# A change to a kernel

A Trainium2 kernel in raw Bass. Each change is traced through the code before it is run; then its result is given, and at the end why.

## The inputs

From the reference program:

~~~python
kernel_name = 'mk_gnn_preln_d4_gnn_r16_04ef42'
~~~

The reference program's inputs, by name, type and shape:

~~~text
x: float32 [3125, 64]
src: int32 [100000]
dst: int32 [100000]
edge_attr_64: float32 [100000, 64]
L0_gnn_Wl: float32 [64, 64]
L0_gnn_Wr: float32 [64, 64]
L0_gnn_att: float32 [1, 4, 16]
L0_gnn_W1: float32 [64, 128]
L0_gnn_b1: float32 [64]
L0_gnn_W2: float32 [64, 64]
L0_gnn_b2: float32 [64]
L1_gnn_W1: float32 [192, 64]
L1_gnn_b1: float32 [64]
L1_gnn_W2: float32 [192, 64]
L1_gnn_b2: float32 [64]
L2_gnn_W: float32 [64, 128]
L2_gnn_b: float32 [64]
L3_gnn_W_att: float32 [64, 512]
L3_gnn_att_src: float32 [8, 64]
L3_gnn_att_dst: float32 [8, 64]
L3_gnn_bias_att: float32 [64]
L3_gnn_W1: float32 [64, 128]
L3_gnn_b1: float32 [128]
L3_gnn_W2: float32 [128, 64]
L3_gnn_b2: float32 [64]
L3_gnn_ln1_g: float32 [64]
L3_gnn_ln1_b: float32 [64]
L3_gnn_ln2_g: float32 [64]
L3_gnn_ln2_b: float32 [64]
~~~

## The kernel

This version passes the check below. Parts that the changes do not touch are left out, as marked.

~~~python
import concourse.bass as bass
from concourse import mybir
from contextlib import ExitStack
import numpy as np
N, D, E = 3125, 64, 100000
P = 128
NC = -(-N // P)
NF = N // P
NR = N - NF * P
NP = NC * P
EP = 125
EC = E // EP
GT = 8
NG = E // (GT * P) + NC
NT = NG * GT
assert NG % 4 == 2 and NG <= P
NG0 = 2 * NG
SG = EC // (2 * GT)
HT = GT // 2
SR = NG // 4
ST = EC // (4 * HT) - SR
MID = (NG - 10) // 4
assert MID >= ST + 2 and (SR + ST) * 4 * HT == EC
REC = D + 2
EPS, SLOPE = 1e-5, 0.2
PM, DENC = 256, 448
VA = 5
BIG = 1e30
H0, H3 = 4, 8
LG = 11
SW = 1 << LG
KEYOFF = 13 << 20
KEYINF = (NC << 20) + P
BT = 16
NB = 93
MT = NB * BT
CJ = NC + 3
NFIL = NC * CJ
KP = 80
assert E // P + NC * NC + 3 * NC <= MT
def build(nc, t, out):
    F, I, U, BF = mybir.dt.float32, mybir.dt.int32, mybir.dt.uint32, mybir.dt.bfloat16
    ALU, ACT, AX = mybir.AluOpType, mybir.ActivationFunctionType, mybir.AxisListType.X
    ctx = ExitStack()
    with ctx:
        def sb(name, shape, dt=F):
            return ctx.enter_context(nc.sbuf_tensor(name, shape, dt))
        def ps(name, shape):
            return ctx.enter_context(nc.psum_tensor(name, shape, F))
        def sem(name):
            return ctx.enter_context(nc.semaphore(name))
        rec = nc.dram_tensor("rec_dram", (P * NT, REC), F).ap()
        recv = rec.rearrange("(p t) f -> p t f", p=P)
        slist = nc.dram_tensor("slist_dram", (P * NT, 2), F).ap()
        slv = slist.rearrange("(p t) f -> p t f", p=P)
        tab = [nc.dram_tensor(f"tab{k}_dram", (NP, w), F).ap() for k, w in ((0, D), (1, D + H3))]
        mt = nc.dram_tensor("mt_dram", (NB, P, BT * P), BF).ap()
# ... lines 58 to 70 left out
        jtab = sb("jtab", [1, MT], I)
# ... lines 72 to 75 left out
        arena = sb("arena", [P, 13312])
        arena2 = sb("arena2", [P, 6628])
        def cols(k, dt=F):
            v = arena[0:EP, k * EC:(k + 1) * EC]
            return v if dt == F else v.bitcast(dt)
# ... lines 81 to 84 left out
        slot = [cols(8), cols(9)]
# ... lines 86 to 94 left out
        at = [H3 * D]
        def under_V3(parts, *shape):
            size = int(np.prod(shape))
            at[0] += size
            names = "abc"[:len(shape)]
            return V3f[0:parts, at[0] - size:at[0]].rearrange(f"p ({' '.join(names)}) -> p {' '.join(names)}", **dict(zip(names, shape)))
# ... lines 101 to 113 left out
        G = sb("G", [P, 4, GT, D + H3])
# ... lines 115 to 133 left out
        V0 = sb("V0", [P, 2, GT, H0, D // H0 + 1])
        junk = sb("junk", [P, 2, GT * P], BF)
        ohf_ = oh[:].rearrange("p r t n -> p (r t n)")
        SB_ = [G[:].rearrange("p r t f -> p (r t f)")[:, 0:SW], ohf_[:, 0:SW]]
        bkoh = ohf_.bitcast(BF)[0:EP, :].rearrange("p (q f) -> p q f", q=2)[:, :, 0:2 * KP * NC].rearrange("p q (l c b) -> p q l c b", l=2, b=NC)
        KI = ohf_[:, 0:MT].bitcast(I)
        KI2 = ohf_[:, SW:SW + MT].bitcast(I)
        SL = G[:].rearrange("p r t f -> p (r t f)").bitcast(BF)[:, 0:MT]
        DL = G[:].rearrange("p r t f -> p (r t f)").bitcast(BF)[:, MT:2 * MT]
        mst = ohf_.bitcast(BF)[:, 2 * SW:4 * SW].rearrange("p (q f) -> p q f", q=2)
        Dg = junk[0:NC].rearrange("p q f -> p (q f)").bitcast(F)[:, 0:NFIL]
        kfm_i = arena2[:, 2200:2200 + NFIL].bitcast(I)
        itab = arena2[0:1, 2112:2112 + MT // 4].bitcast(I)
        kfm = arena2[:, 2200:2200 + NFIL]
        mring = ohf_.bitcast(BF).rearrange("p (r t n) -> p r t n", r=4, n=P)
        hsp = V3f.bitcast(BF)[:, 0:NC * 3 * D]
        hspv = hsp.rearrange("p (c k d) -> p c k d", k=3, d=D)
        X = sb("X", [P, NC, D])
        Hn = sb("Hn", [P, NC, D])
        M = sb("M", [P, NC * H3])
        AS = sb("AS", [P, NC, 2 * H3])
        Dn = arena2[:, 0:NC * H3]
        rden, rden0 = (arena2[:, k * NC * H3:(k + 1) * NC * H3].rearrange("p (c h) -> p c h", h=H3) for k in (2, 3))
        b1c0 = sb("b1c0", [D, 1]); b1c3 = sb("b1c3", [2 * D, 1])
        st = sb("st", [P, 4, NC])
        invdeg = sb("invdeg", [P, NC])
        hasin = sb("hasin", [P, NC])
        nbr_r = sb("nbr_r", [P, NC, D])
        deg = sb("deg", [P, NC])
        def area(k, n=1):
            return arena[:, k * NC * D:(k + n) * NC * D]
        GL = area(0).rearrange("p (c d) -> p c d", d=D)
        GR = area(3).rearrange("p (c d) -> p c d", d=D)
        NRT = area(1, 2)[0:D, :]
        CAT = area(4, 2).rearrange("p (c d) -> p c d", d=2 * D)
        T = area(6, 2)
        XC = arena2[:, 3328:3328 + NC * D].rearrange("p (c d) -> p c d", d=D)
        SQ = arena2[:, 3328 + NC * D:3328 + 2 * NC * D].rearrange("p (c d) -> p c d", d=D)
        A0 = arena2[:, 3328 + NC * D:3328 + NC * D + NC * H0 * (D // H0 + 1)]
        T2 = area(4, 2)
        own = {H0: area(4, 2).bitcast(BF)[:, 0:NC * 3 * D], H3: arena2[:, 4 * NC * H3:4 * NC * H3 + NC * 3 * H3 // 2].bitcast(BF)}
        TT = [ohT[:, q].rearrange("p t n -> p (t n)").bitcast(F) for q in range(2)]
        TB3 = arena[:, 0:NC * (D + H3)].rearrange("p (c d) -> p c d", d=D + H3)
        OUTN = XC
        acc3 = arena[:, 0:NC * H3 * D]
        wraw = sb("wraw", [D, 7 * D])
        WT = sb("WT", [P, 5, D])
# ... lines 181 to 189 left out
        acc = ps("acc", [P, 4 * 512])
        accw = ps("accw", [P, 512])
        pu = ps("pu", [P, 512])
        pt = ps("pt", [P, 1024])
        ptb = pt[:, 0:512].bitcast(BF)
        psT = pt[:, 512:1024].bitcast(BF)
        names = """iota sel rcp jdone const keys v cnt tot tcol end gm ct ctab rows blank fill attr0 attr1 recst pd scat0 scat1 sst
            sscat0 sscat1 sscat2 sscat3 rob rld0 rld1 rld2 rld3 roh rmm vl slist x wts wtp wtc lnv lns tsrc tp tc lin ev tb up upc xp
            aoh aohf atr aoht apen aown au asp ast asc abc amx amn amp acr apm ad aw av aag aA
            doh dohf dtr doht dpen down du dsp dst dsc dbc dmx dmn dmp dcr dpm dd dw dv dva dag dA
            dden ddn coh cmm init3
            fac ftp ftc fmm out
            bk bkm pdg pbc srt stp moh mmm mev mo0 mo1 ml0 ml1 ml2 ml3 pix""".split()
        names += [f"{x}{k}{r}" for x in "ad" for k in "jg" for r in range(4)]
        S = {x: sem("s_" + x) for x in names}
        attr_v = t["edge_attr_64"].rearrange("(p j) d -> p j d", p=EP)
        block = ctx.enter_context(nc.Block())
        def ring_slot(a, r):
            slot = (a.r + r * NB) % 4
            return slot, (len(range(slot, r * NB, 4)) + a.turn + 1) * 16
        def pairs(eng, n, body):
            for q in range(2):
                body(0, q, True)
            with eng.Fori(1, n) as i:
                for q in range(2):
                    body(i, q, False)
        class Group:
            def __init__(self, i, t):
                self.g, self.r, self.q, self.turn = i * 4 + t, t % 4, t % 2, i + t // 4
        def after(eng, which, val):
            if not (isinstance(val, int) and val <= 0):
                eng.wait_ge(which, val)
        def quads(eng, n, body, begin=0, end=None):
            if begin == 0:
                for t in range(4):
                    body(Group(0, t))
            turns = n // 4 if end is None else end
            if turns > max(begin, 1):
                with eng.Fori(max(begin, 1), turns) as i:
                    for t in range(4):
                        body(Group(i, t))
            if end is None:
                for t in range(n % 4):
                    body(Group(n // 4, t))
        def pipe(eng, n, step, part=1, between=None, extra=None):
            def at(i, t, all_in=False):
                step(*[Group(i, t + d) if all_in or 0 <= 4 * i + t + d < n else None for d in (2, 1, 0, -1)])
            turns = (n - 2) // 4
# ... lines 238 to 255 left out
        def _(sp):
# ... lines 257 to 287 left out
            def matrices_out(a):
                sp.wait_ge(S["mev"], 2 * a.g + 2)
                sp.dma_start(mt[bass.ds(a.g, 1)].rearrange("o p f -> p (o f)"), mst[:, a.q, :]).then_inc(S[f"mo{a.q}"], 16)
            quads(sp, NB, matrices_out)
            for q in range(2):
                sp.wait_ge(S[f"scat{q}"], SG * 16 * GT)
            def recs(a):
                after(sp, S["rmm"], a.g - 3)
                sp.dma_start(G[:, a.r, :, 0:REC], recv[:, bass.ds(a.g * GT, GT), :]).then_inc(S[f"rld{a.r}"], 16)
            quads(sp, NG, recs)
            def table(k, n, src):
                sp.wait_ge(S["tsrc"], n)
                sp.dma_start(tab[k].rearrange("(c p) d -> p c d", p=P), src).then_inc(S["tb"], 16)
            def stage_gathers(x, n, R0, mid=None):
                def body(a):
                    after(sp, S[f"{x}g{a.r}"], (R0[a.r] + a.turn) * 16 * GT)
                    sp.dma_start(jst[:, a.r, :], jidx[:, bass.ds(a.g * GT, GT)]).then_inc(S[f"{x}j{a.r}"], 16)
                if mid is None:
                    quads(sp, n, body)
                    return
                quads(sp, n, body, 0, mid)
                for r in range(4):
                    sp.wait_ge(S[f"sscat{r}"], (SR + ST) * 16 * HT)
                sp.dma_start(slraw[:], slv).then_inc(S["slist"], 16)
                quads(sp, n, body, mid, mid + 2)
                sp.wait_ge(S["jdone"], 2)
                quads(sp, n, body, mid + 2)
            table(0, 1, GR)
            sp.wait_ge(S["jdone"], 1)
            stage_gathers("a", NG0, (0,) * 4, MID)
            sp.wait_ge(S["aag"], NG0)
            for r in range(3):
                def matrices_in(a):
                    slot, _ = ring_slot(a, r)
                    after(sp, S["cmm"], r * NB + a.g - 3)
                    sp.dma_start(mring[:, slot].rearrange("p t n -> p (t n)"), mt[bass.ds(a.g, 1)].rearrange("o p f -> p (o f)")
                                 ).then_inc(S[f"ml{slot}"], 16)
                quads(sp, NB, matrices_in)
            table(1, 5, TB3)
            stage_gathers("d", NG, (0,) * 4)
            sp.wait_ge(S["xp"], 1)
            sp.dma_start(out[0:NF * P, :].rearrange("(c p) d -> p c d", p=P), OUTN[:, 0:NF, :]).then_inc(S["out"], 16)
            sp.dma_start(out[NF * P:N, :], OUTN[0:NR, NF, :]).then_inc(S["out"], 16)
            sp.wait_ge(S["out"], 32)
        @block.gpsimd
        def _(gp):
            gp.iota(iota_i[:], [[1, P]], base=0, channel_multiplier=0).then_inc(S["iota"], 1)
            gp.iota(pidx_i[:, 7:8], [[0, 1]], base=0, channel_multiplier=1).then_inc(S["pix"], 1)
            gp.iota(kfm_i, [[32, NC], [1, CJ]], base=0, channel_multiplier=0).then_inc(S["pix"], 1)
            gp.memset(ones[:], 1.0).then_inc(S["const"], 1)
            gp.memset(zrow[:], 0.0).then_inc(S["const"], 1)
# ... lines 339 to 358 left out
            gp.wait_ge(S["fill"], 16 * 3)
            def hold(sem_, val, count):
                gp.wait_ge(S["pd"], count)
                gp.wait_ge(sem_, val)
                nc.gpsimd.tensor_tensor(pdum[:, 1:2], pdum[:, 0:1], pdum[:, 0:1], ALU.add).then_inc(S["pd"], 1)
            def scatter_recs(i, q, first):
                hold(S[f"attr{q}"], (i + 1) * 16, i * 4 + 2 * q + 1)
                hold(S["recst"], (2 * i + q + 1) * 3, i * 4 + 2 * q + 2)
                for k in range(GT):
                    gp.indirect_dma_start(rec[:, :], bass.IndirectOffsetOnAxis(ap=rowst[:, q, k:k + 1], axis=0),
                                          recst[:, q, k, :], None).then_inc(S[f"scat{q}"], 16)
            pairs(gp, SG, scatter_recs)
            def scatter_s(g, r, count):
                hold(S["sst"], (g + 1) * 3, count)
                for k in range(HT):
                    gp.indirect_dma_start(slist[:, :], bass.IndirectOffsetOnAxis(ap=rowst[:, r, k:k + 1], axis=0),
                                          sst[:, r, k, :], None).then_inc(S[f"sscat{r}"], 16)
            quads(gp, 4 * SR, lambda a: scatter_s(a.g, a.r, SG * 4 + 1 + a.g))
            held = [SG * 4 + 4 * SR + 1]
            def gather(x, n, R0, k, wd, freed, scatters=0):
                gp.wait_ge(S["tb"], 16 * (k + 1))
                def rows(a, base, per):
                    at = base + a.g * per
                    hold(S[f"{x}j{a.r}"], (R0[a.r] + a.turn + 1) * 16, at)
                    which, val = freed(a)
                    if isinstance(val, int) and val <= 0:
                        which, val = S[f"{x}j{a.r}"], 16
                    hold(which, val, at + 1)
                    for j in range(GT):
                        gp.indirect_dma_start(G[:, a.r, j, 0:wd], None, tab[k][:, :],
                                              bass.IndirectOffsetOnAxis(ap=jst[:, a.r, j:j + 1], axis=0)).then_inc(S[f"{x}g{a.r}"], 16)
                def rows_and_scatter(a):
                    rows(a, held[0], 3)
                    scatter_s(a.g + 4 * SR, a.r, held[0] + a.g * 3 + 2)
                if scatters:
                    quads(gp, n, rows_and_scatter, 0, scatters)
                    held[0] += 4 * scatters
                quads(gp, n, lambda a: rows(a, held[0], 2), scatters)
                held[0] += 2 * n
            gather("a", NG0, (0,) * 4, 0, D, lambda a: (S["av"], a.g - 3), ST)
            gather("d", NG, (0,) * 4, 1, D + H3, lambda a: (S["dag"], a.g - 3))
        @block.scalar
        def _(act):
            A = nc.scalar
            act.wait_ge(S["wtp"], 1)
            A.copy(WT[0:D, :, :], pt[0:D, 0:5 * D].rearrange("p (k d) -> p k d", d=D)).then_inc(S["wtc"], 1)
            for k in (2, 4):
                A.copy(WT[D:2 * D, k, :], pt[D:2 * D, k * D:(k + 1) * D]).then_inc(S["wtc"], 1)
            ntc, nln = [0], [0]
            def transposed(K, dst=None):
                for b in range(-(-NC // 4)):
                    m = min(4, NC - 4 * b) * P
                    act.wait_ge(S["tp"], ntc[0] + 1)
                    bank = (ntc[0] % 2) * 512
                    A.copy((T if dst is None else dst)[0:K, b * 512:b * 512 + m], pt[0:K, bank:bank + m]).then_inc(S["tc"], 1)
                    ntc[0] += 1
            def sqrt_():
                nln[0] += 1
                act.wait_ge(S["lnv"], nln[0])
                A.activation(st[:, 2, :], st[:, 1, :], ACT.Sqrt).then_inc(S["lns"], 1)
            def ff_up(n0, func, K, b1):
                for g in range(8):
                    act.wait_ge(S["up"], n0 + g + 1)
                    A.activation(T2[0:K, g * 400:(g + 1) * 400], (pu, accw)[g % 2][0:K, 0:400], func, bias=b1[:]).then_inc(S["upc"], 1)
            sqrt_()
            transposed(D)
            act.wait_ge(S["rows"], 2)
            def stage(i, q, first):
                c = bass.ds((i * 2 + q) * GT, GT)
                if not first:
                    act.wait_ge(S[f"scat{q}"], i * 16 * GT)
                nc.scalar.dma_start(recst[:, q, :, 0:D], attr_v[:, c, :]).then_inc(S[f"attr{q}"], 16)
                nc.scalar.copy(recst[:, q, :, D:D + 1], idf[1][:, c].unsqueeze(2)).then_inc(S["recst"], 1)
                nc.scalar.copy(recst[:, q, :, D + 1:D + 2], lof[0][:, c].unsqueeze(2)).then_inc(S["recst"], 1)
                nc.scalar.copy(rowst[:, q, :], rowidx[0][:, c]).then_inc(S["recst"], 1)
# ... lines 434 to 436 left out
            def stage_s(s, r, turn):
                c = bass.ds(s * HT, HT)
                after(act, S[f"sscat{r}"], turn * 16 * HT)
                nc.scalar.copy(sst[:, r, :, 0:1], idf[0][:, c].unsqueeze(2)).then_inc(S["sst"], 1)
                nc.scalar.copy(sst[:, r, :, 1:2], lof[1][:, c].unsqueeze(2)).then_inc(S["sst"], 1)
                nc.scalar.copy(rowst[:, r, 0:HT], rowidx[1][:, c]).then_inc(S["sst"], 1)
            def rec_oh(a):
                act.wait_ge(S["roh"], a.g + 1)
                after(act, S["rmm"], a.g - 1)
                nc.scalar.copy(ohb[:, a.q], oh[:, a.r]).then_inc(S["rob"], 1)
            def rec_oh_and_stage(a):
                rec_oh(a)
                stage_s(a.g, a.r, a.turn)
# ... lines 450 to 454 left out
                def rescale(b):
                    act.wait_ge(S[x + "mn"], 3 * b.g + 2)
                    after(act, S[x + "A"], 2 * (b.g - 1))
                    A.activation(cr[:, b.q, 0:H], cr[:, b.q, 0:H], ACT.Exp).then_inc(S[x + "cr"], 1)
                def step(z, a, b, c):
                    def weighted(k):
                        for h in range(H):
                            last = A.activation(V3[:, k, h, :], G[:, c.r, k, 0:D], ACT.Copy,
                                                scale=w[:, c.q, k * H + h:k * H + h + 1])
                        last.then_inc(S[x + "va"], 1)
# ... lines 465 to 521 left out
        def _(v):
            V = nc.vector
            n = [0]
            def link(ins):
                n[0] += 1
                ins.then_inc(S["v"], 1)
                v.wait_ge(S["v"], n[0])
# ... lines 529 to 544 left out
            with v.Fori(0, NC) as b:
                bs = iota[0:EP, bass.ds(b, 1)]
                for l in range(2):
                    V.tensor_scalar(mask[l], bkf[l], bs, 0.0, ALU.is_equal, ALU.add,
                                    accum_out=cnt[l][:, bass.ds(b, 1)]).then_inc(S["cnt"], 1)
                v.wait_ge(S["cnt"], b * 2 + 2)
            v.wait_ge(S["tot"], 1)
# ... lines 552 to 564 left out
            v.wait_ge(S["ct"], 1)
            V.tensor_scalar(ctab[:, :], acc[0:1, 0:2 * NG], float(NC - 1), None, ALU.min).then_inc(S["ctab"], 1)
            with v.Fori(0, NC) as b:
                bs = iota[0:EP, bass.ds(b, 1)]
# ... lines 569 to 571 left out
                for l in range(2):
                    V.tensor_tensor_scan(pos[l], sone, mask[l], off[l][:, bass.ds(b, 1)], ALU.mult, ALU.add).then_inc(S["vl"], 1)
                v.wait_ge(S["vl"], b * 7 + 4)
                V.memset(vdum[:, 0:1], 0.0).then_inc(S["vl"], 1)
                for l in range(2):
                    V.copy_predicated(slot[l], mask[l].bitcast(U), pos[l]).then_inc(S["vl"], 1)
                v.wait_ge(S["vl"], b * 7 + 7)
            for l in range(2):
# ... lines 580 to 584 left out
                link(V.scalar_tensor_tensor(slot[l], pos[0], float(NT), pos[1], ALU.mult, ALU.add))
                V.tensor_copy(rowidx[l][:], slot[l]).then_inc(S["rows"], 1)
            def bucket_ones(i, q, first):
                c = bass.ds((i * 2 + q) * KP, KP)
                if not first:
                    v.wait_ge(S["bkm"], i * 2 + q - 1)
                for l in range(2):
                    V.tensor_tensor(bkoh[:, q, l], iota[0:EP, 0:NC].unsqueeze(1).to_broadcast([EP, KP, NC]),
                                    bkf[l][:, c].unsqueeze(2).to_broadcast([EP, KP, NC]), ALU.is_equal).then_inc(S["bk"], 1)
            pairs(v, EC // (2 * KP), bucket_ones)
            link(V.memset(SB_[0], float(KEYINF - KEYOFF)))
# ... lines 596 to 599 left out
            link(V.tensor_tensor(keys, keys, lof[1], ALU.add))
            v.wait_ge(S["pix"], 2)
            link(V.tensor_copy(kcol[:], pidx_i[:, 7:8]))
            for q in range(7):
# ... lines 604 to 606 left out
            link(V.tensor_scalar(kfm, kfm_i, float(1 << 15), float(-(NC << 20)), ALU.mult, ALU.add))
            v.wait_ge(S["bkm"], EC // KP)
            count = pu[0:NC, 160:160 + NC]
            tiles, ti, need = pads[:, 0:NC], pads[:, 32:32 + NC], pads[:, 64:64 + CJ]
# ... lines 611 to 627 left out
            def norm(dst, src, g=None, b=None):
                link(V.tensor_reduce(st[:, 0, :], src, AX, ALU.add))
                link(V.tensor_scalar(st[:, 0, :], st[:, 0, :], 1.0 / D, None, ALU.mult))
                link(V.tensor_tensor(XC, src, st[:, 0, :].unsqueeze(2).to_broadcast([P, NC, D]), ALU.subtract))
                link(V.tensor_tensor(SQ, XC, XC, ALU.mult))
                link(V.tensor_reduce(st[:, 1, :], SQ, AX, ALU.add))
                V.tensor_scalar(st[:, 1, :], st[:, 1, :], 1.0 / D, EPS, ALU.mult, ALU.add).then_inc(S["lnv"], 1)
                nln[0] += 1
                v.wait_ge(S["lns"], nln[0])
                link(V.reciprocal(st[:, 3, :], st[:, 2, :]))
                link(V.tensor_tensor(XC, XC, st[:, 3, :].unsqueeze(2).to_broadcast([P, NC, D]), ALU.mult))
                if g is None:
                    link(V.tensor_scalar(dst, XC, 0.0, None, ALU.max))
                else:
                    link(V.tensor_tensor(XC, XC, lnb[:, g, :].unsqueeze(1).to_broadcast([P, NC, D]), ALU.mult))
                    link(V.tensor_tensor(dst, XC, lnb[:, b, :].unsqueeze(1).to_broadcast([P, NC, D]), ALU.add))
# ... lines 644 to 649 left out
            def parts_of(rows, H, width):
                p = [own[H].rearrange("p (c k d) -> p c k d", k=3, d=width)[:, :, k, :] for k in range(3)]
                left = SQ[:, :, 0:width]
                link(V.tensor_copy(p[0], rows))
                link(V.tensor_tensor(left, rows, p[0], ALU.subtract))
                link(V.tensor_copy(p[1], left))
                link(V.tensor_tensor(p[2], left, p[1], ALU.subtract))
# ... lines 657 to 674 left out
                def halves(buf, lo, step):
                    if size is None:
                        return buf.rearrange("p (g k d) -> p g k d", k=2, d=dist)[:, :, lo, :]
                    both = buf.rearrange("p (o r g k d) -> p o r g k d", r=2, g=size // (2 * dist), k=2, d=dist)
                    return [both[:, :, r, :, lo if r == 0 or not step else 1 - lo, :] for r in range(2)]
# ... lines 680 to 691 left out
            def signed(k):
                buf = SB_[at[0]]
                link(V.tensor_scalar(buf, buf, sgn[:, k - LG:k - LG + 1], None, ALU.mult))
# ... lines 695 to 720 left out
            V.memset(vdum[:, 0:1], 0.0).then_inc(S["srt"], 1)
            v.wait_ge(S["stp"], 4 * turned[0] + 4)
            link(V.tensor_copy(KI.rearrange("p (g b) -> p b g", b=BT), acc[:, :].rearrange("p (b g) -> p b g", g=P)[:, :, 0:NB]))
            link(V.tensor_scalar(KI2, KI, 255, None, ALU.bitwise_and))
# ... lines 725 to 732 left out
            def matrix_ones(u, q):
                after(v, S["mmm"], u - 1)
                for o, lo in ((ohT, SL), (ohb, DL)):
                    V.tensor_tensor(o[:, q], iotab[:].unsqueeze(1).to_broadcast([P, GT, P]),
                                    lo[:, bass.ds(u * GT, GT)].unsqueeze(2).to_broadcast([P, GT, P]), ALU.is_equal).then_inc(S["moh"], 1)
            def matrix_kept(u, q, slot, uses):
                v.wait_ge(S["mmm"], u + 1)
                after(v, S[f"mo{slot}"], uses * 16)
                V.tensor_copy(mst[:, slot, q * GT * P:(q + 1) * GT * P], acc[:, q * GT * P:(q + 1) * GT * P]).then_inc(S["mev"], 1)
            def matrices(a):
                matrix_ones(a.g * 2, 0)
                if not (isinstance(a.g, int) and a.g == 0):
                    matrix_kept(a.g * 2 - 1, 1, 1 - a.q, (a.turn - a.r // 4) * 2 + a.r // 2 - 1 if a.q else a.turn * 2 + a.r // 2 - 1)
                matrix_ones(a.g * 2 + 1, 1)
                matrix_kept(a.g * 2, 0, a.q, a.turn * 2 + a.r // 2)
            quads(v, NB, matrices)
            matrix_kept(2 * NB - 1, 1, (NB - 1) % 2, (NB - 1) // 2)
            for q in range(2):
                v.wait_ge(S[f"mo{q}"], 16 * len(range(q, NB, 2)))
            def rec_tiles(a):
                v.wait_ge(S[f"rld{a.r}"], (a.turn + 1) * 16)
                c = bass.ds(a.g * GT, GT)
                V.tensor_copy(jidx[:, c].unsqueeze(2), G[:, a.r, :, D:D + 1]).then_inc(S["rcp"], 1)
                V.tensor_copy(iloc[:, c].unsqueeze(2), G[:, a.r, :, D + 1:REC]).then_inc(S["rcp"], 1)
                after(v, S["rmm"], a.g - 3)
                V.tensor_tensor(oh[:, a.r], iota1.unsqueeze(1).to_broadcast([P, GT, P]),
                                G[:, a.r, :, D + 1:REC].to_broadcast([P, GT, P]), ALU.is_equal).then_inc(S["roh"], 1)
# ... lines 760 to 766 left out
            deg_b = invdeg[:].unsqueeze(2).to_broadcast([P, NC, D])
            V.tensor_tensor(nbr_r[:], nbr_r[:], deg_b, ALU.mult).then_inc(S["ev"], 1)
            V.memset(vdum[:, 0:1], 0.0).then_inc(S["jdone"], 1)
            def second_list():
                v.wait_ge(S["slist"], 16)
                link(V.tensor_copy(iloc[:, NT:2 * NT], slraw[:, :, 1]))
                link(V.tensor_copy(jidx[:, NT:2 * NT], slraw[:, :, 0]))
                V.memset(vdum[:, 3:4], 0.0).then_inc(S["jdone"], 1)
            def chunk_of(g):
                return nc.values_load(ctab[0:1, bass.ds(g, 1)], engines=[mybir.EngineType.DVE], min_val=0, max_val=NC - 1,
                                      skip_runtime_bounds_check_because="the table is capped at the last chunk")
            def onehots(o, which, a):
                V.tensor_tensor(o, iotab[:].unsqueeze(1).to_broadcast([P, GT, P]),
                                iloc[:, bass.ds(a.g * GT, GT)].unsqueeze(2).to_broadcast([P, GT, P]),
                                ALU.is_equal).then_inc(which, 1)
            def attention(x, n, H):
                HD = D // H0 + 1 if H == H0 else D
# ... lines 784 to 804 left out
                def step(z, a, b, c):
                    def maxima(heads):
                        for h in heads:
                            v.wait_ge(S[x + "bc"], H * b.g + h + 1)
                            after(v, S[x + "mx"], H * b.g + h - 1)
                            V.memset(vdum[:, 1 + h % 2:2 + h % 2], 0.0)
                            V.tensor_tensor_reduce(out=junk[:, h % 2], in0=pen[:, b.q].rearrange("p t n -> p (t n)"),
                                                   in1=acc[:, (h % 2) * 1024:(h % 2) * 1024 + 1024], scale=1.0, scalar=-BIG,
                                                   op0=ALU.add, op1=ALU.max, accum_out=mx[:, b.q, h:h + 1]).then_inc(S[x + "mx"], 1)
                    def add_up():
                        cc = chunk_of(c.g)
                        v.wait_ge(S[x + "ag"], c.g + 1)
                        v.wait_ge(S[x + "cr"], c.g + 1)
                        at = 2 * c.g
                        after(v, S[x + "A"], at)
                        so = Asum[:, bass.ds(cc * (H * HD), H * HD)]
                        V.tensor_tensor(so.rearrange("p (h d) -> p h d", h=H), so.rearrange("p (h d) -> p h d", h=H),
                                        cr[:, c.q, 0:H].unsqueeze(2).to_broadcast([P, H, HD]), ALU.mult).then_inc(S[x + "A"], 1)
                        v.wait_ge(S[x + "A"], at + 1)
                        V.tensor_tensor(so, so, accw[:, 0:H * HD], ALU.add).then_inc(S[x + "A"], 1)
                    def add_weights():
                        dn = Dn[:, bass.ds(chunk_of(c.g) * H, H)]
                        v.wait_ge(S["dden"], c.g + 1)
                        v.wait_ge(S[x + "cr"], c.g + 1)
                        after(v, S["ddn"], 2 * c.g)
                        V.tensor_tensor(dn, dn, cr[:, c.q, 0:H], ALU.mult).then_inc(S["ddn"], 1)
                        v.wait_ge(S["ddn"], 2 * c.g + 1)
                        V.tensor_tensor(dn, dn, pu[:, DENC:DENC + H], ALU.add).then_inc(S["ddn"], 1)
# ... lines 833 to 858 left out
                    if a:
# ... lines 860 to 863 left out
                        if H == H0:
# ... lines 865 to 870 left out
                            after(v, S[x + "d"], 3 * (a.g - 1))
                            V.tensor_reduce(s_a, work[:].rearrange("p t (h d) -> p (t h) d", h=H0), AX, ALU.add).then_inc(S[x + "u"], 1)
                        else:
                            after(v, S[x + "d"], 3 * (a.g - 1))
# ... lines 875 to 884 left out
                        V.tensor_copy(p3[0], s3).then_inc(S[x + "sp"], 1)
                        v.wait_ge(S[x + "sp"], 4 * a.g + 1)
                        V.tensor_tensor(r3, s3, p3[0], ALU.subtract).then_inc(S[x + "sp"], 1)
                        V.tensor_tensor(p3[1], s3, p3[0], ALU.subtract).then_inc(S[x + "sp"], 1)
                        v.wait_ge(S[x + "sp"], 4 * a.g + 3)
                        V.tensor_tensor(p3[2], r3, p3[1], ALU.subtract).then_inc(S[x + "sp"], 1)
# ... lines 891 to 897 left out
                    if b:
# ... lines 899 to 902 left out
                        pm = (accw if H == H0 else pu)[:, PM:PM + 3 * wd].rearrange("p (t k h) -> p t h k", k=3, h=H)
                        V.tensor_reduce(mne[:, 0:wd].rearrange("p (t h) -> p t h", h=H), pm, AX, ALU.add).then_inc(S[x + "d"], 1)
                        v.wait_ge(S[x + "d"], 3 * b.g + 1)
                        V.tensor_tensor(w_b, sc[:, b.q, 0:wd], mne[:, 0:wd], ALU.subtract).then_inc(S[x + "d"], 1)
# ... lines 907 to 930 left out
            n[0] += 1
            V.tensor_copy(CAT[:, :, D:2 * D], Hn[:]).then_inc(S["ev"], 1)
            v.wait_ge(S["lin"], 3)
            link(V.tensor_tensor(X[:], X[:], acc_n, ALU.add))
            def split_rows():
                link(V.tensor_copy(hspv[:, :, 0, :], Hn[:]))
                link(V.tensor_tensor(SQ, Hn[:], hspv[:, :, 0, :], ALU.subtract))
                link(V.tensor_copy(hspv[:, :, 1, :], SQ))
                V.tensor_tensor(hspv[:, :, 2, :], SQ, hspv[:, :, 1, :], ALU.subtract).then_inc(S["tsrc"], 1)
            norm(Hn[:], X[:])
            split_rows()
            for r in range(3):
                v.wait_ge(S["cmm"], (r + 1) * NB)
                link(V.tensor_copy(CAT[:, :, 0:D], Hn[:]))
                link(V.tensor_tensor(CAT[:, :, D:2 * D], acc_n, deg_b, ALU.mult))
                if r == 2:
                    link(V.tensor_tensor(CAT[:, :, D:2 * D], CAT[:, :, D:2 * D], Hn[:], ALU.subtract))
                V.memset(vdum[:, 0:1], 0.0).then_inc(S["ev"], 1)
                v.wait_ge(S["lin"], 4 + r)
                if r == 0:
                    link(V.tensor_scalar(Hn[:], acc_n, 0.0, None, ALU.max))
                    split_rows()
                    continue
                if r == 1:
                    link(V.tensor_scalar(XC, acc_n, 0.0, None, ALU.max))
                else:
                    link(V.tensor_tensor(XC, acc_n, hasin[:].unsqueeze(2).to_broadcast([P, NC, D]), ALU.mult))
# ... lines 958 to 994 left out
        def _(pe):
# ... lines 996 to 1010 left out
            def bucket_count(i, q, first):
                pe.wait_ge(S["bk"], 4 * i + 2 * q + 2)
                for k in range(KP):
                    last = nc.tensor.matmul(pu[0:NC, 160:160 + NC], bkoh[:, q, 0, k, :], bkoh[:, q, 1, k, :],
                                            start=first and q == 0 and k == 0, stop=True, skip_group_check=True)
                last.then_inc(S["bkm"], 1)
            pairs(pe, EC // (2 * KP), bucket_count)
            pe.wait_ge(S["wts"], 16 * 31)
# ... lines 1019 to 1025 left out
            def transposes(src, K):
                for b in range(-(-NC // 4)):
                    if ntp[0] >= 2:
                        pe.wait_ge(S["tc"], ntp[0] - 1)
                    bank = (ntp[0] % 2) * 512
                    for j in range(min(4, NC - 4 * b)):
                        last = nc.tensor.transpose(pt[0:K, bank + j * P:bank + (j + 1) * P], src[:, 4 * b + j, :], ident[:])
                    last.then_inc(S["tp"], 1)
                    ntp[0] += 1
            def product(parts, width, bk=None):
                pe.wait_ge(S["tc"], ntp[0])
                for c in range(NC):
                    o = acc[:, c * width:(c + 1) * width]
                    for n, (TL, K, R) in enumerate(parts):
                        last = nc.tensor.matmul(o, TL[0:K, c * P:(c + 1) * P], R, start=n == 0, stop=n == len(parts) - 1 and bk is None)
                    if bk is not None:
                        last = nc.tensor.matmul(o, ones[0:1, :], bias[:, bk, :], start=False, stop=True)
                last.then_inc(S["lin"], 1)
            def hidden(W, K, n0):
                pe.wait_ge(S["tc"], ntp[0])
                for g in range(8):
                    if g >= 2:
                        pe.wait_ge(S["upc"], n0 + g - 1)
                    nc.tensor.matmul((pu, accw)[g % 2][0:W.shape[1], 0:400], W, T[0:K, g * 400:(g + 1) * 400],
                                     start=True, stop=True).then_inc(S["up"], 1)
                pe.wait_ge(S["upc"], n0 + 8)
            def zero_acc():
                for k in range(4):
                    nc.tensor.matmul(acc[:, k * 512:(k + 1) * 512], zrow[0:1, 0:P], zrow[0:1, :], start=True, stop=True,
                                     skip_group_check=True)
                zero_accw()
            def zero_accw():
                nc.tensor.matmul(accw[:, :], zrow[0:1, 0:P], zrow[0:1, :], start=True, stop=True, skip_group_check=True)
# ... lines 1059 to 1065 left out
            def chunk_of(g):
                return nc.values_load(ctab[0:1, bass.ds(g, 1)], engines=[mybir.EngineType.PE], min_val=0, max_val=NC - 1,
                                      skip_runtime_bounds_check_because="the table is capped at the last chunk")
            pe.wait_ge(S["pdg"], 1)
            for h in range(2):
                last = nc.tensor.matmul(pt[:, h * 512:h * 512 + NFIL // 2], ones[0:NC, :], Dg[:, h * NFIL // 2:(h + 1) * NFIL // 2],
                                        start=True, stop=True)
            last.then_inc(S["pbc"], 1)
            at = 0
            for k in range(15):
                pe.wait_ge(S["srt"], k + 1)
                if k % 2 == 0:
                    at = (at + (LG * (LG + 1) // 2 if k == 0 else 1 + LG)) % 2
                else:
                    at = (at + 1 + (k + 1) // 2) % 2
                for b in range(16):
                    last = nc.tensor.transpose(acc[:, b * P:(b + 1) * P], SB_[at][:, b * P:(b + 1) * P], ident[:])
                    if b % 4 == 3:
                        last.then_inc(S["stp"], 1)
            def matrix_mm(a):
                for q in range(2):
                    u = a.g * 2 + q
                    pe.wait_ge(S["moh"], u * 2 + 2)
                    after(pe, S["mev"], u - 1)
                    for k in range(GT):
                        last = nc.tensor.matmul(acc[:, (q * GT + k) * P:(q * GT + k + 1) * P], ohT[:, q, k, :], ohb[:, q, k, :],
                                                start=True, stop=True)
                    last.then_inc(S["mmm"], 1)
            quads(pe, NB, matrix_mm)
            pe.wait_ge(S["mev"], 2 * NB)
            zero_acc()
            def rec_mm(a):
                chunk = chunk_of(a.g)
                pe.wait_ge(S["rob"], a.g + 1)
                pe.wait_ge(S["roh"], a.g + 1)
                o, od = acc[:, bass.ds(chunk * D, D)], accw[:, bass.ds(chunk, 1)]
                for k in range(GT):
                    nc.tensor.matmul(o, oh[:, a.r, k, :], G[:, a.r, k, 0:D], start=False, stop=True, skip_group_check=True)
                    last = nc.tensor.matmul(od, ohb[:, a.q, k, :], onesb[:], start=False, stop=True, skip_group_check=True)
                last.then_inc(S["rmm"], 1)
            quads(pe, NG, rec_mm)
            def attention(x, n, H, width):
                sel = sel0 if H == H0 else sel3
                HD = D // H0 + 1 if H == H0 else D
                pmb = accw if H == H0 else pu
                def step(z, a, b, c):
                    def spread(h):
                        after(pe, S[x + "mx"], H * b.g + h - 1)
                        for j in range(2):
                            last = nc.tensor.matmul(acc[:, (h % 2) * 1024 + j * 512:(h % 2) * 1024 + j * 512 + 512], sel[:, h, :],
                                                    sT[0:3 * H, b.q, j * 512:(j + 1) * 512], start=True, stop=True)
                        last.then_inc(S[x + "bc"], 1)
                    def own_rows():
                        at = chunk_of(a.g) * (3 * width)
                        pe.wait_ge(S[x + "oht"], a.g + 1)
                        after(pe, S[x + "u"], (4 if H == H0 else 2) * (a.g - 1) + 1)
                        for k in range(GT):
                            for j in range(3):
                                last = nc.tensor.matmul(pu[:, k * width:(k + 1) * width], ohT[:, a.q, k, :],
                                                        own[H][:, bass.ds(at + j * width, width)], start=j == 0, stop=j == 2)
                        last.then_inc(S[x + "own"], 1)
                    def parts_transposed():
                        pe.wait_ge(S[x + "sp"], 4 * (a.g + 1))
                        after(pe, S[x + "sc"], a.g)
                        pa = part[:, a.q].rearrange("p t k h -> p (t k h)")
                        for k in range(GT):
                            last = nc.tensor.transpose(psT[0:3 * H, k * P:(k + 1) * P], pa[:, k * 3 * H:(k + 1) * 3 * H], identb[:])
                        last.then_inc(S[x + "st"], 1)
                    def gathered(k):
                        if H == H0:
                            left = V0[:, c.q, k].rearrange("p h e -> p (h e)")
                        else:
                            left = V3[:, k].rearrange("p h d -> p (h d)")
                            if k < GT - VA:
                                pe.wait_ge(S[x + "v"], (GT - VA) * c.g + k + 1)
                            else:
                                pe.wait_ge(S[x + "va"], VA * c.g + k - (GT - VA) + 1)
                        m = nc.tensor.matmul(accw[:, 0:H * HD], oh[:, c.r, k, :], left, start=k == 0, stop=k == GT - 1)
                        if k == GT - 1:
                            m.then_inc(S[x + "ag"], 1)
# ... lines 1146 to 1193 left out
                        parts_transposed()
                pipe(pe, n, step)
            pe.wait_ge(S["ev"], 3)
            pe.wait_ge(S["jdone"], 1)
            pe.wait_ge(S["sel"], 8)
            attention("a", NG0, H0, D)
            pe.wait_ge(S["ev"], 4)
            transposes(CAT, 2 * D)
            hidden(WT[:, 2, :], 2 * D, 0)
            product([(T2, D, WT[0:D, 3, :])], D, 0)
            for r in range(3):
                pe.wait_ge(S["tsrc"], 2 + r)
                zero_acc()
                def mean_mm(a):
                    slot, landed = ring_slot(a, r)
                    pe.wait_ge(S[f"ml{slot}"], landed)
                    for g in range(BT // 4):
                        chunk = nc.values_load(itab[0:1, bass.ds(a.g * (BT // 4) + g, 1)], engines=[mybir.EngineType.PE], min_val=0, max_val=NC - 1,
                                               skip_runtime_bounds_check_because="the table is capped at the last chunk")
                        o = acc[:, bass.ds(chunk * D, D)]
                        for k in range(4):
                            rows = nc.values_load(jtab[0:1, bass.ds(a.g * BT + g * 4 + k, 1)], engines=[mybir.EngineType.PE], min_val=0,
                                                  max_val=NC - 1, skip_runtime_bounds_check_because="the table is capped at the last chunk")
                            for m in range(3):
                                last = nc.tensor.matmul(o, mring[:, slot, g * 4 + k, :], hsp[:, bass.ds(rows * (3 * D) + m * D, D)],
                                                        start=False, stop=True, skip_group_check=True)
                    last.then_inc(S["cmm"], 1)
                quads(pe, NB, mean_mm)
                pe.wait_ge(S["ev"], 5 + r)
                transposes(CAT, 2 * D)
                if r == 0:
                    transposes(nbr_r[:], D)
                if r < 2:
                    product([(T, 2 * D, W1a[:, r, :]), (NRT, D, W1b[:, r, :])], D, 1 + r)
                else:
                    product([(T, 2 * D, WT[:, 4, :])], D, 3)
            pe.wait_ge(S["ev"], 8)
            transposes(Hn[:], D)
            product([(T, D, Asd[:].rearrange("p s h -> p (s h)"))], 2 * H3)
# ... lines 1233 to 1254 left out
_INS = ['x', 'src', 'dst', 'edge_attr_64', 'L0_gnn_Wl', 'L0_gnn_Wr', 'L0_gnn_att', 'L0_gnn_W1', 'L0_gnn_b1', 'L0_gnn_W2', 'L0_gnn_b2',
# ... lines 1256 to 1258 left out
def kernel(**inputs):
# ... lines 1260 to 1265 left out
    for name in _INS:
        a = _np.ascontiguousarray(inputs[name])
        arrays[f"in_{name}_dram"] = a
        args[name] = nc.dram_tensor(f"in_{name}_dram", a.shape, _mybir.dt.from_np(a.dtype), kind="ExternalInput").ap()
    out = nc.dram_tensor("out_0_dram", (N, D), _mybir.dt.float32, kind="ExternalOutput").ap()
# ... lines 1271 to 1274 left out
~~~

## The check

Each version is built for the chip and then run in the instruction-level simulator with its race detector on. The run must end, and the outputs must be finite and agree with the reference within bounds. A version can fail by a data race, a semaphore race, a deadlock, NaN or inf, wrong values, a read of memory that it has not written, or a refusal by the build. The simulator fills memory that was never written with NaN and refuses most reads of bytes that still belong to an earlier tile.

## Change 1, to the kernel above

~~~diff
--- before.py
+++ after.py
@@ -143,7 +143,7 @@
         mst = ohf_.bitcast(BF)[:, 2 * SW:4 * SW].rearrange("p (q f) -> p q f", q=2)
         Dg = junk[0:NC].rearrange("p q f -> p (q f)").bitcast(F)[:, 0:NFIL]
         kfm_i = arena2[:, 2200:2200 + NFIL].bitcast(I)
-        itab = arena2[0:1, 2112:2112 + MT // 4].bitcast(I)
+        itab = arena[0:1, 12800:12800 + MT // 4].bitcast(I)
         kfm = arena2[:, 2200:2200 + NFIL]
         mring = ohf_.bitcast(BF).rearrange("p (r t n) -> p r t n", r=4, n=P)
         hsp = V3f.bitcast(BF)[:, 0:NC * 3 * D]
@@ -164,7 +164,8 @@
             return arena[:, k * NC * D:(k + n) * NC * D]
         GL = area(0).rearrange("p (c d) -> p c d", d=D)
         GR = area(3).rearrange("p (c d) -> p c d", d=D)
-        NRT = area(1, 2)[0:D, :]
+        NRT = arena2[0:D, 0:2 * NC * D]
+        SUM3 = area(0, 3)
         CAT = area(4, 2).rearrange("p (c d) -> p c d", d=2 * D)
         T = area(6, 2)
         XC = arena2[:, 3328:3328 + NC * D].rearrange("p (c d) -> p c d", d=D)
@@ -199,7 +200,7 @@
             doh dohf dtr doht dpen down du dsp dst dsc dbc dmx dmn dmp dcr dpm dd dw dv dva dag dA
             dden ddn coh cmm init3
             fac ftp ftc fmm out
-            bk bkm pdg pbc srt stp moh mmm mev mo0 mo1 ml0 ml1 ml2 ml3 pix""".split()
+            cadd bk bkm pdg pbc srt stp moh mmm mev mo0 mo1 ml0 ml1 ml2 ml3 pix""".split()
         names += [f"{x}{k}{r}" for x in "ad" for k in "jg" for r in range(4)]
         S = {x: sem("s_" + x) for x in names}
         attr_v = t["edge_attr_64"].rearrange("(p j) d -> p j d", p=EP)
@@ -219,6 +220,9 @@
         def after(eng, which, val):
             if not (isinstance(val, int) and val <= 0):
                 eng.wait_ge(which, val)
+        def group_sum(a, g):
+            at = (a.q * 2 + g // 2) * 512 + (g % 2) * 3 * D
+            return acc[:, at:at + 3 * D]
         def quads(eng, n, body, begin=0, end=None):
             if begin == 0:
                 for t in range(4):
@@ -319,7 +323,7 @@
             for r in range(3):
                 def matrices_in(a):
                     slot, _ = ring_slot(a, r)
-                    after(sp, S["cmm"], r * NB + a.g - 3)
+                    after(sp, S["cmm"], (r * NB + a.g - 3) * (BT // 4))
                     sp.dma_start(mring[:, slot].rearrange("p t n -> p (t n)"), mt[bass.ds(a.g, 1)].rearrange("o p f -> p (o f)")
                                  ).then_inc(S[f"ml{slot}"], 16)
                 quads(sp, NB, matrices_in)
@@ -379,22 +383,20 @@
                 gp.wait_ge(S["tb"], 16 * (k + 1))
                 def rows(a, base, per):
                     at = base + a.g * per
+                    which, val = freed(a)
+                    after(gp, which, val)
                     hold(S[f"{x}j{a.r}"], (R0[a.r] + a.turn + 1) * 16, at)
-                    which, val = freed(a)
-                    if isinstance(val, int) and val <= 0:
-                        which, val = S[f"{x}j{a.r}"], 16
-                    hold(which, val, at + 1)
                     for j in range(GT):
                         gp.indirect_dma_start(G[:, a.r, j, 0:wd], None, tab[k][:, :],
                                               bass.IndirectOffsetOnAxis(ap=jst[:, a.r, j:j + 1], axis=0)).then_inc(S[f"{x}g{a.r}"], 16)
                 def rows_and_scatter(a):
-                    rows(a, held[0], 3)
-                    scatter_s(a.g + 4 * SR, a.r, held[0] + a.g * 3 + 2)
+                    rows(a, held[0], 2)
+                    scatter_s(a.g + 4 * SR, a.r, held[0] + a.g * 2 + 1)
                 if scatters:
                     quads(gp, n, rows_and_scatter, 0, scatters)
                     held[0] += 4 * scatters
-                quads(gp, n, lambda a: rows(a, held[0], 2), scatters)
-                held[0] += 2 * n
+                quads(gp, n, lambda a: rows(a, held[0], 1), scatters)
+                held[0] += n
             gather("a", NG0, (0,) * 4, 0, D, lambda a: (S["av"], a.g - 3), ST)
             gather("d", NG, (0,) * 4, 1, D + H3, lambda a: (S["dag"], a.g - 3))
         @block.scalar
@@ -940,9 +942,22 @@
             norm(Hn[:], X[:])
             split_rows()
             for r in range(3):
-                v.wait_ge(S["cmm"], (r + 1) * NB)
+                link(V.memset(SUM3, 0.0))
+                def add_group(a):
+                    chunks = nc.values_load_multi_w_load_instructions(
+                        itab[0:1, bass.ds(a.g * (BT // 4), BT // 4)], engines=[mybir.EngineType.DVE], min_val=0, max_val=NC - 1,
+                        skip_runtime_bounds_check_because="the table is capped at the last chunk")[1]
+                    for g in range(BT // 4):
+                        done = (r * NB + a.g) * (BT // 4) + g
+                        o = SUM3[:, bass.ds(chunks[g] * (3 * D), 3 * D)]
+                        v.wait_ge(S["cmm"], done + 1)
+                        after(v, S["cadd"], done)
+                        V.tensor_tensor(o, o, group_sum(a, g), ALU.add).then_inc(S["cadd"], 1)
+                quads(v, NB, add_group)
+                v.wait_ge(S["cadd"], (r + 1) * NB * (BT // 4))
                 link(V.tensor_copy(CAT[:, :, 0:D], Hn[:]))
-                link(V.tensor_tensor(CAT[:, :, D:2 * D], acc_n, deg_b, ALU.mult))
+                link(V.tensor_reduce(XC, SUM3.rearrange("p (c k d) -> p c d k", k=3, d=D), AX, ALU.add))
+                link(V.tensor_tensor(CAT[:, :, D:2 * D], XC, deg_b, ALU.mult))
                 if r == 2:
                     link(V.tensor_tensor(CAT[:, :, D:2 * D], CAT[:, :, D:2 * D], Hn[:], ALU.subtract))
                 V.memset(vdum[:, 0:1], 0.0).then_inc(S["ev"], 1)
@@ -1203,21 +1218,19 @@
             product([(T2, D, WT[0:D, 3, :])], D, 0)
             for r in range(3):
                 pe.wait_ge(S["tsrc"], 2 + r)
-                zero_acc()
                 def mean_mm(a):
                     slot, landed = ring_slot(a, r)
                     pe.wait_ge(S[f"ml{slot}"], landed)
                     for g in range(BT // 4):
-                        chunk = nc.values_load(itab[0:1, bass.ds(a.g * (BT // 4) + g, 1)], engines=[mybir.EngineType.PE], min_val=0, max_val=NC - 1,
-                                               skip_runtime_bounds_check_because="the table is capped at the last chunk")
-                        o = acc[:, bass.ds(chunk * D, D)]
+                        done = (r * NB + a.g) * (BT // 4) + g
+                        rows = nc.values_load_multi_w_load_instructions(
+                            jtab[0:1, bass.ds(a.g * BT + g * 4, 4)], engines=[mybir.EngineType.PE], min_val=0, max_val=NC - 1,
+                            skip_runtime_bounds_check_because="the table is capped at the last chunk")[1]
+                        after(pe, S["cadd"], done - 7)
                         for k in range(4):
-                            rows = nc.values_load(jtab[0:1, bass.ds(a.g * BT + g * 4 + k, 1)], engines=[mybir.EngineType.PE], min_val=0,
-                                                  max_val=NC - 1, skip_runtime_bounds_check_because="the table is capped at the last chunk")
-                            for m in range(3):
-                                last = nc.tensor.matmul(o, mring[:, slot, g * 4 + k, :], hsp[:, bass.ds(rows * (3 * D) + m * D, D)],
-                                                        start=False, stop=True, skip_group_check=True)
-                    last.then_inc(S["cmm"], 1)
+                            last = nc.tensor.matmul(group_sum(a, g), mring[:, slot, g * 4 + k, :], hsp[:, bass.ds(rows[k] * (3 * D), 3 * D)],
+                                                    start=k == 0, stop=k == 3, skip_group_check=True)
+                        last.then_inc(S["cmm"], 1)
                 quads(pe, NB, mean_mm)
                 pe.wait_ge(S["ev"], 5 + r)
                 transposes(CAT, 2 * D)
~~~

### Trace

1. Hunks in order.
- `itab` moves from `arena2` 2112 to `arena[0:1, 12800:13172]`.
- `NRT` moves to `arena2[0:D, 0:3200]`; new `SUM3 = area(0, 3)`, `arena` columns 0..4799.
- New semaphore `cadd`.
- `group_sum(a, g)`: 192 columns of `acc` at `(a.q*2 + g//2)*512 + (g%2)*192`.
- SP's `cmm` wait is scaled by 4.
- GpSimd `rows`: one `hold` in place of two, a plain `after` on `freed`, new `pd` counts.
- VectorE: memset of `SUM3`, `add_group` reads PSUM and adds, `tensor_reduce` into `XC`.
- PE: `zero_acc()` removed, four matmuls per group with start/stop, wait on `cadd`, one `cmm` per group.

2. Space. `area(6, 2)` ends at 8*1600 = 12800, so `itab` starts after `T` and ends at 13172, inside 13312. `NRT` ends at 3200, below `XC` at 3328, and covers the old `itab` and `kfm`, which belong to the sort phase. It also covers `Dn`, `rden`, `rden0` (columns 0..799) and `own[H3]` (800..1099). The writers and readers of `rden`, `rden0` and `itab` are left out. `SUM3` covers `GL`, the old `NRT` and `GR` = `area(3)`. `GR` is stored by `table(0, 1, GR)`; GpSimd waits `tb >= 16` before the "a" gathers, which feed the attention that precedes the memset. `CAT` begins at 6400, clear of `SUM3`.

3. GpSimd counts. Does each `hold` still wait for exactly the previous one? In the scatter part, group g holds at `held+2g` and `held+2g+1`, over g = 0..4*ST-1. The next count is `held+8*ST`. After `held += 4*ST` the plain part starts at g = 4*ST with `at = held_old + 4*ST + 4*ST`, which matches. After `held += n` the value is `held_old + 4*ST + n`, the `pd` count after the holds issued, and gather "d" starts there. The wait on `av` or `dag` stays, as `after(gp, which, val)` ahead of the hold, skipped for g = 0..3 where `a.g - 3 <= 0`. The counts are continuous.

4. SP and `cmm`. PE now adds 4 per batch. Slot reuse for batch n = r*93+g needs batch n-4 finished, that is `cmm >= (n-3)*4`, which is the new wait. For r=0, g=4 it is 4; for r=1, g=0 it is 360, batches 0..89 done, and slot (0+93)%4 = 1 was last used by batch 89. The ring is closed by that wait.

5. Accumulation flags. Groups g=0 and g=1 share bank `2q`, columns 0..191 and 192..383; g=2 and g=3 share bank `2q+1`. The Trainium skill, PSUM — Partial Sum Buffer, says a `first_mm` matmul clears the written-bits of the whole bank, not the data. Group 0 finishes its four matmuls before group 1's `start`, so its sum is kept, and each group overwrites on k=0. Dropping `zero_acc()` costs no value, and it held no waits. 384 columns fit the 512 of a bank.

6. Region reuse. Batch n+2 has the same q within a round, so group `done` reuses the region of `done-8`. `after(pe, S["cadd"], done - 7)` needs `cadd >= done-7`, meaning adds 0..done-8 complete. For done=8 it waits 1, add 0. The same bytes are protected within a round. Across rounds: batch 92 has q=0 and r=1 batch 0 has q=0, done=372 waits only 365, but `pe.wait_ge(S["ev"], 5 + r)` follows `v.wait_ge(S["cadd"], 372)`, and `tsrc` comes after VectorE's `acc_n` read. That boundary holds.

7. Is the bank, not only the bytes, kept to one engine? First trip, r=0, batch 0:
- PE writes group 0 into `acc[:, 0:192]`, bank 0, all 128 partitions; `last.then_inc(S["cmm"], 1)` gives 1.
- PE goes on to g=1, done=1: `after(pe, S["cadd"], -6)` emits nothing. Four matmuls write `acc[:, 192:384]`, bank 0.
- VectorE passes `v.wait_ge(S["cmm"], done + 1)` at 1 and reads `group_sum(a, 0)` = `acc[:, 0:192]`, bank 0.
Nothing makes PE's group 1 wait for add 0, and nothing makes add 0 wait for `cmm >= 2`. Middle trip, batch 46: done=184 and 185 share bank 0; PE's group 185 waits `cadd >= 178`, while add 184 waits `cmm >= 185`. Last trip, r=2, batch 92: done=1114 and 1115 share bank 1, PE waits only 1108. A second overlap: PE's group 8 (bank 0, columns 0..191) waits `cadd >= 1`, while add 1 reads bank 0, columns 192..383, unordered against it. The Trainium skill, PSUM — Partial Sum Buffer, states that a TensorE write and a VectorE read on one bank and quadrant collide even at disjoint columns, and that the guard must be by bank and quadrant. This is raw Bass and no drain or barrier is written here, so only the written waits order these two accesses. The access pair is unordered on every schedule, from the first batch: a PSUM bank conflict.

8. VectorE operands. `tensor_tensor(o, o, group_sum)` has one PSUM input and an fp32 SBUF output, which is legal. Consecutive adds to the same chunk are ordered by `after(v, S["cadd"], done)`; the memset is linked before add 0. For r=1, done=372 waits 372, already reached. The largest offset is 24*192+192 = 4800, the end of `SUM3`. The reduce view `p c d k` sums the three parts into `XC` of shape [P, 25, 64]; `XC` is rewritten later only after the linked multiply.

9. Deadlock. PE group d needs add d-8, add d needs PE group d, SP batch n needs PE batch n-4. Every chain points to a lower index, so no cycle forms. `cadd` and `cmm` each have one incrementing engine and reach 1116.

10. Build. One more semaphore is small against the 256 on the core, of which some are reserved. `values_load_multi_w_load_instructions` is new on PE and DVE; the Trainium skill does not say what it allows, and no verdict rests on it. The `hsp` slice ends at 24*192+192 = 4800, its length, and 192 moving columns are under 512.

11. Weighing. The counts in steps 3, 4, 6 and 9 close. The overlaps of `NRT` with `rden0` and the new `itab` place depend on lines left out and stay only possible. The fault that follows from printed lines is step 7: PE's matmuls for group 1 and VectorE's read of group 0 meet in bank `2q` with no wait between them, on the first batch of the first round and on every later batch. The forecast is a data race by PSUM bank conflict, unless the build refuses the new load call first.

Verdict before the run: it fails with a data race (chance of passing: 17 in 100).

### Result

The version failed with a data race.

~~~text
PsumBankConflict: PSUM bank conflict (core 0): DVE READ(acc) and the earlier PE WRITE(acc) both use PSUM bank 0, partitions 0-31, and nothing orders them: the earlier instruction is PE instruction #20282 and engine DVE is only synchronized with PE instructions through #20278.
Prior Instruction I-12784 :  PE Matmult out=[dt.float32@acc_set+192:[[2048, 128], [1, 192]]] in=[dt.bfloat16@V3_set:R[PE_tmp_12782][[8192, 128], [1, 192]], dt.bfloat16@oh_set+896:[[8192, 128], [1, 128]]] start_tensor_calc=False stop_tensor_calc=True tile_size=(128, 128) tile_position=(0, 0)  update:S[s_cmm]++1
Current Instruction I-6904 : DVE TensorTensor out=[dt.float32@arena_set:R[DVE_tmp_6909][[13312, 128], [1, 192]]] in=[dt.float32@arena_set:R[DVE_tmp_6909][[13312, 128], [1, 192]], dt.float32@acc_set:[[2048, 128], [1, 192]]] op=AluOpType.add  update:S[s_cadd]++1
~~~

## Trying a fix

Step 7 found it. PE #20282 is group 1's last matmul, at `acc` offset 192 in bank 0; the DVE add reads offset 0 and is ordered only through #20278, group 0's last. A repair must give each group outstanding its own bank and guard that bank's reuse.

~~~diff
--- before.py
+++ after.py
@@ -222,5 +222,5 @@
                 eng.wait_ge(which, val)
         def group_sum(a, g):
-            at = (a.q * 2 + g // 2) * 512 + (g % 2) * 3 * D
+            at = g * 512
             return acc[:, at:at + 3 * D]
         def quads(eng, n, body, begin=0, end=None):
@@ -1227,5 +1227,5 @@
                             jtab[0:1, bass.ds(a.g * BT + g * 4, 4)], engines=[mybir.EngineType.PE], min_val=0, max_val=NC - 1,
                             skip_runtime_bounds_check_because="the table is capped at the last chunk")[1]
-                        after(pe, S["cadd"], done - 7)
+                        after(pe, S["cadd"], done - 3)
                         for k in range(4):
                             last = nc.tensor.matmul(group_sum(a, g), mring[:, slot, g * 4 + k, :], hsp[:, bass.ds(rows[k] * (3 * D), 3 * D)],
~~~

Group `done` now fills bank `done % 4`, last read by add `done - 4`, and `cadd >= done - 3` covers that add. The next writer, `done + 4`, waits for add `done`, so both directions close. Each `start` clears only its own bank. Waits still point to lower indices, so no deadlock appears. The remaining risk is a fault hidden later, above all in `arena2` under the moved `NRT`, whose neighbours rest on left-out lines. Chance of passing: 85 in 100.

The patched version passed the check.

The run confirms that one bank per group and `done - 3` remove the conflict; the patched version was not run on a chip. The patch cures the fault and gives up the eight-group lead for four; `a` in `group_sum(a, g)` is left unused. The sentence "A repair must give each group outstanding its own bank" is too strong: waits that keep both engines off a shared bank would also do.

## Why change 1 failed

The deciding rule is the one that step 7 cites: a TensorE write and a VectorE read on one bank and quadrant collide even at disjoint columns, raising an error and mostly giving the reader wrong data. By that rule group 1's matmuls and add 0 would collide on a chip whenever the two accesses overlap in time (not run). The old code read these sums from `acc_n` only after `cmm >= (r + 1) * NB`.

The trace in hindsight. Step 7 decided it. Its second overlap, group 8 against add 1, is gone in the patched version, where each bank has one group at a time. Step 2 is false in "`SUM3` covers `GL`, the old `NRT` and `GR` = `area(3)`": `area(0, 3)` ends at column 4799 and `GR` spans 4800..6399, outside it. Step 2 is also wrong about `itab`: its readers are printed, in `mean_mm` before the change and in `add_group` after it, so the table is still in use in all three rounds and does not belong to the sort phase alone. Steps 2 and 10 left open doubts about left-out lines and unknown builder behaviour. The build accepted `values_load_multi_w_load_instructions`. The patched version keeps the new `NRT` and `itab` places, which settles those doubts for the simulator only.

To carry over. When a raw Bass change lets two of TensorE, VectorE and ScalarE work in PSUM at the same time, reading or writing, map each region to its bank of 512 fp32 columns. Then check that the waits keep any two engines from accessing the same bank and quadrant at the same time, not only the same columns.
